# A change to a kernel

A Trainium2 kernel in Tile for eight cores. Each change is traced through the code before it is run; then its result is given, and at the end why.

## The inputs

From the reference program:

~~~python
kernel_name = 'mk_conv_preact_d1_conv_nchw96_1f175a'
_drawn_inputs = setup_float32
def setup_float32(seed: int = 0):
    np.random.seed(seed)
    _w = jnp.asarray
    def _rec_inputs():
        import jax
        import jax.numpy as jnp
        _gk = jax.random.key(0)
        x = -0.0002221 + 1 * jax.random.normal(jax.random.fold_in(_gk, 1), (4, 96, 256, 256), jnp.float32)
        return x
    x = _rec_inputs()
    def _L0_conv_setup():
        import jax, jax.numpy as jnp
        import numpy as np
        from jax import lax
        DIM = 96
        HID = int(DIM * 2.0)
        C2 = HID * 2
        P = 8
        B, H, W = (4, 256, 256)
        def _dwconv(x, w):
            return lax.conv_general_dilated(x, w, window_strides=(1, 1), padding='SAME', feature_group_count=x.shape[1], dimension_numbers=('NCHW', 'OIHW', 'NCHW'))
        key = jax.random.key(0)
        ks = jax.random.split(key, 7)
        x = jax.random.normal(ks[0], (B, DIM, H, W), dtype=jnp.float32)
        w_in = jax.random.normal(ks[1], (C2, DIM), dtype=jnp.float32) * (1.0 / np.sqrt(DIM))
        w_dw = jax.random.normal(ks[2], (C2, 1, 3, 3), dtype=jnp.float32) * (1.0 / 3.0)
        w_dw3 = jax.random.normal(ks[3], (HID, 1, 3, 3), dtype=jnp.float32) * (1.0 / 3.0)
        w_dw5 = jax.random.normal(ks[4], (HID, 1, 5, 5), dtype=jnp.float32) * (1.0 / 5.0)
        fft_filt = jnp.ones((C2, 1, 1, P, P // 2 + 1), dtype=jnp.float32)
        w_out = jax.random.normal(ks[5], (DIM, HID), dtype=jnp.float32) * (1.0 / np.sqrt(HID))
        return {'x': x, 'w_in': w_in, 'w_dw': w_dw, 'w_dw3': w_dw3, 'w_dw5': w_dw5, 'fft_filt': fft_filt, 'w_out': w_out}
    _L0_conv_all = _L0_conv_setup()
    _L0_conv_in = {k: v for k, v in _L0_conv_all.items() if k in ('w_in', 'w_dw', 'w_dw3', 'w_dw5', 'fft_filt', 'w_out', )}
    del _L0_conv_all
    return {
        "x": x,
        "L0_conv_w_in": _L0_conv_in["w_in"],
        "L0_conv_w_dw": _L0_conv_in["w_dw"],
        "L0_conv_w_dw3": _L0_conv_in["w_dw3"],
        "L0_conv_w_dw5": _L0_conv_in["w_dw5"],
        "L0_conv_fft_filt": _L0_conv_in["fft_filt"],
        "L0_conv_w_out": _L0_conv_in["w_out"],
    }
def setup_float32(seed=0):
    import zlib
    import numpy as np
    out = dict(_drawn_inputs(seed))
    spreads = {'L0_conv_fft_filt': (1.0, 0.2)}
    factors = {}
    for name, (base, spread) in spreads.items():
        noise = np.random.default_rng([zlib.crc32(name.encode()), seed]).standard_normal(out[name].shape)
        drawn = base * np.exp(spread * noise) if base else spread * noise
        out[name] = jnp.asarray(drawn.astype(out[name].dtype))
    for name, factor in factors.items():
        out[name] = (out[name] * factor).astype(out[name].dtype)
    return out
def setup_inputs():
    return {k: jnp.asarray(v).astype(jnp.bfloat16) for k, v in setup_float32(0).items()}
~~~

## The kernel

This version passes the check below. Parts that the changes do not touch are left out, as marked.

~~~python
import ml_dtypes
import numpy as np
def dft_basis():
    F=[];G=[]
    yy,xx=np.meshgrid(np.arange(8),np.arange(8),indexing='ij')
    seen=set()
    for ky in range(8):
        for kx in range(8):
            if (ky,kx) in seen: continue
            ny,nx=(-ky)%8,(-kx)%8
            seen.add((ky,kx)); seen.add((ny,nx))
            ph=2*np.pi*(ky*yy+kx*xx)/8
            if kx<=4: a=(ky,kx)
            else: a=(ny,nx)
            row=np.zeros((8,5))
            if a[1] in (0,4):
                row[a[0],a[1]]+=.5; row[(-a[0])%8,a[1]]+=.5
            else: row[a[0],a[1]]=1
            if (ky,kx)==(ny,nx):
                F.append(np.cos(ph).ravel()/8); G.append(row.ravel())
            else:
                F.append(np.cos(ph).ravel()*np.sqrt(2)/8); G.append(row.ravel())
                F.append(np.sin(ph).ravel()*np.sqrt(2)/8); G.append(row.ravel())
    return np.array(F),np.array(G)
F,SEL=dft_basis()
Fi=F.reshape(64,8,8)
def put(T,idx,h,r,c,v=1.0):
    T[idx,h*64:h*64+64]+=v*Fi[:,r,c]
def tabs():
    W0=np.zeros((128,49,128))
    for kx in range(2):
        for a in range(8):
            for b in range(8):
                col=kx*64+a*8+b
                for dr in range(-3,4):
                    for dc in range(-3,4):
                        r=4+a+dr; c=4+b+dc-8*kx
                        if 0<=r<16 and 0<=c<8: put(W0[col],(dr+3)*7+dc+3,r//8,r%8,c)
    top=np.zeros((32,105,128)); bot=np.zeros((32,105,128)); left=np.zeros((32,105,128)); right=np.zeros((32,105,128))
    for a in range(4):
        for b in range(8):
            for sr in range(-2,3):
                for ur in range(-1,2):
                    for dc in range(-3,4):
                        idx=((sr+2)*3+ur+1)*7+dc+3
                        c=4+b+dc
                        r=a+sr+ur
                        if a+sr>=0 and r>=0: put(top[a*8+b],idx,c//8,r,c%8)
                        r=4+a+sr+ur
                        if 4+a+sr<=7 and r<=7: put(bot[a*8+b],idx,c//8,r,c%8)
    for a in range(8):
        for b in range(4):
            for sc in range(-2,3):
                for uc in range(-1,2):
                    for dr in range(-3,4):
                        idx=((sc+2)*3+uc+1)*7+dr+3
                        r=4+a+dr
                        c=b+sc+uc
                        if b+sc>=0 and c>=0: put(left[a*4+b],idx,r//8,r%8,c)
                        c=4+b+sc+uc
                        if 4+b+sc<=7 and c<=7: put(right[a*4+b],idx,r//8,r%8,c)
    cor=np.zeros((4,16,225,128))
    for q in range(4):
        bt=q//2; rt=q%2
        for a in range(4):
            for b in range(4):
                ra=a+4*bt; cb=b+4*rt
                for sr in range(-2,3):
                    for sc in range(-2,3):
                        if not(0<=ra+sr<=7 and 0<=cb+sc<=7): continue
                        for ur in range(-1,2):
                            for uc in range(-1,2):
                                r=ra+sr+ur;c=cb+sc+uc
                                if 0<=r<=7 and 0<=c<=7:
                                    put(cor[q,a*4+b],((sr+2)*5+sc+2)*9+(ur+1)*3+uc+1,bt,r,c)
    return W0,top,bot,left,right,cor
def aggs():
    A49=np.zeros((225,49));AR=np.zeros((225,105));AC=np.zeros((225,105))
    E5=np.zeros((25,225));E9=np.zeros((9,225));E3=np.zeros((9,225))
    for sr in range(-2,3):
        for sc in range(-2,3):
            for ur in range(-1,2):
                for uc in range(-1,2):
                    t=((sr+2)*5+sc+2)*9+(ur+1)*3+uc+1
                    A49[t,(sr+ur+3)*7+sc+uc+3]=1
                    AR[t,((sr+2)*3+ur+1)*7+sc+uc+3]=1
                    AC[t,((sc+2)*3+uc+1)*7+sr+ur+3]=1
                    E5[(sr+2)*5+sc+2,t]=1
                    E9[(ur+1)*3+uc+1,t]=1
                    if abs(sr)<=1 and abs(sc)<=1: E3[(sr+1)*3+sc+1,t]=1
    return A49,AR,AC,E5,E9,E3
# ... lines 92 to 99 left out
BF = mybir.dt.bfloat16
F32 = mybir.dt.float32
I32 = mybir.dt.int32
ALU = mybir.AluOpType
ACTF = mybir.ActivationFunctionType
ET = mybir.EngineType
PSUM = bass.MemoryType.PSUM
AX = mybir.AxisListType
def input_shard_spec():
    return {
        "x": (("core_a", "core_b"), None, None, None),
        "L0_conv_w_dw3": ("hbm", None, None, None),
        "L0_conv_w_dw5": ("hbm", None, None, None),
    }
def _const(nc, arr, name):
    return nc.inline_tensor(np.ascontiguousarray(arr).astype(ml_dtypes.bfloat16), name=name)
def _route(arm, rank):
    base = arm.logical - arm.logical % 8
    phys = logical_to_physical_core_id(base + rank, arm.node_id_4, trn_type="TRN2")
    return PhysicalAddress.from_phys(phys, node_id=arm.node_id_4), phys
def _mask(arm, frm, to):
    base = arm.logical - arm.logical % 8
    phys = [logical_to_physical_core_id(base + r, arm.node_id_4, trn_type="TRN2") for r in (frm, to)]
    return get_dma_mask_from_physical(*phys)
def _count(arm, frm, to):
    return bin(_mask(arm, frm, to)).count("1")
def kernel(tc, ins, outs):
# ... lines 127 to 132 left out
    pid = nc.partition_id()
    hh = pid % 2
    bq = pid // 2
    kxq = pid // 4
    pq = bq % 2
    groups = [list(range(8))]
    T0, Ttop, Tbot, Tleft, Tright, Tcor = tabs()
    A49, AR, AC, E5, E9, E3 = aggs()
# ... lines 141 to 143 left out
    c_t0 = _const(nc, T0.transpose(1, 0, 2), "c_t0")
# ... lines 145 to 150 left out
    c_fbd = _const(nc, fbd, "c_fbd")
# ... lines 152 to 156 left out
    evn = [0]
    def evac(o, i):
        evn[0] += 1
        if evn[0] % 2:
            nc.scalar.copy(o, i)
        else:
            nc.vector.tensor_copy(o, i)
    with (
        tc.tile_pool(name="keep", bufs=1) as kp,
        tc.tile_pool(name="ps", bufs=1, space=PSUM) as pp,
        tc.tile_pool(name="dram", bufs=1, space=bass.MemoryType.DRAM) as dp,
    ):
        def bank(tag="m", bufs=4):
            return pp.tile([128, 512], F32, tag=tag, bufs=bufs, name=f"ps_{tag}")
        W0 = kp.tile([128, 4, 96, 64], BF, name="W0")
        wp = kp.tile([97, 3, 64], BF, name="wp")
        WO = [kp.tile([128, 3, 96], BF, name=f"WO{i}") for i in range(2)]
        FLR = kp.tile([96, 2, 256, 5], BF, name="FLR")
        landF = dp.tile([4, 96, 2048], BF, name="landF")
        setup = contextlib.ExitStack()
        up = setup.enter_context(tc.tile_pool(name="setup", bufs=1))
        Wf = up.tile([128, 4 * 192 * 48 + 16], BF, name="Wf")
        nc.gpsimd.memset(Wf[:, 4 * 192 * 48 :], 0.0)
        ident = up.tile([128, 128], BF, name="ident")
        nc.sync.dma_start(out=ident[:], in_=c_id[:, :])
        rs = up.tile([96, 1], F32, name="rs")
        xt = up.tile([97, 2, 32, 8, 8], BF, name="xt")
        xlr = up.tile([97, 2, 256, 8], BF, name="xlr")
        nc.vector.memset(xt[96:97], 1.0)
        nc.vector.memset(xlr[96:97], 1.0)
        nmean = up.tile([96, 1], F32, name="nmean")
        with tc.tile_pool(name="stat", bufs=1) as sp:
            cols = sp.tile([128, 2, 32], F32, name="cols")
            xs = [sp.tile([128, 12, 258], BF, name=f"xs{i}") for i in range(3)]
            for t in xs:
                nc.vector.memset(t[:, :, 256:258], 1.0)
            onesf = sp.tile([128, 128], F32, name="onesf")
            nc.vector.memset(onesf[:], 1.0)
            tmp = sp.tile([128, 2, 128], F32, name="tmp")
            wi = sp.tile([96, 2, 96], BF, name="wi")
            wd = sp.tile([96, 2, 9], BF, name="wd")
            ff = sp.tile([96, 2, 40], BF, name="ff")
# ... lines 199 to 206 left out
            w3 = sp.tile([96, 9], BF, name="w3")
            nc.scalar.dma_start(out=w3[:], in_=w_dw3[:, :, :, :].rearrange("c a i j -> c (a i j)"))
            w5 = sp.tile([96, 25], BF, name="w5")
            nc.scalar.dma_start(out=w5[:], in_=w_dw5[:, :, :, :].rearrange("c a i j -> c (a i j)"))
            e5 = sp.tile([25, 225], BF, name="e5")
            nc.scalar.dma_start(out=e5[:], in_=c_e5[:, :])
            e9 = sp.tile([9, 450], BF, name="e9")
            nc.scalar.dma_start(out=e9[:], in_=c_e9[:, :])
            sl = sp.tile([40, 128], BF, name="sl")
            nc.scalar.dma_start(out=sl[:], in_=c_sel[:, :])
            ag = [sp.tile([128, 259], BF, name="ag0"), sp.tile([97, 259], BF, name="ag1")]
            for t, (t0, tn) in enumerate(((0, 128), (128, 97))):
                nc.scalar.dma_start(out=ag[t][:], in_=c_ag[t0 : t0 + tn, :])
            fb = sp.tile([128, 128], BF, name="fb")
            nc.scalar.dma_start(out=fb[:], in_=c_fbd[:, :])
            for p in range(2):
                nc.scalar.dma_start(out=wi[:, p, :], in_=w_in[bass.ds(hh * 96 + 192 * p, 96), :])
            wo = sp.tile([96, 2, 96], BF, name="wo")
            nc.scalar.dma_start(out=wo[:, 0, :], in_=w_out[:, bass.ds(hh * 96, 96)])
            nc.scalar.dma_start(out=wo[:, 1, :], in_=w_out[:, bass.ds(96 - hh * 96, 96)])
            gs = sp.tile([96, 32], BF, name="gs")
# ... lines 228 to 259 left out
            st = sp.tile([128, 64], F32, name="st")
            nc.vector.tensor_copy(st[:], ps[:, 0:64])
            stp = up.tile([128, 64], F32, name="stp")
            with tc.collective(
                replica_groups=groups, shared_outs=[stp[:]], sems=1, alternate_barrier_sems=True
            ) as cc:
                for arm in tc.SwitchCoreId([ET.Pool], n=512):
# ... lines 267 to 271 left out
                    )
                    cc.wait_inc(cc.sems[0], _count(arm, rank ^ 1, rank), acquire=[stp[:]])
            nc.vector.tensor_tensor(st[:], st[:], stp[:], ALU.add)
            sel = sp.tile([96, 2, 32], F32, name="sel")
# ... lines 276 to 281 left out
            mom = sp.tile([96, 2], F32, name="mom")
# ... lines 283 to 285 left out
            msq = sp.tile([96, 1], F32, name="msq")
            nc.vector.tensor_tensor(msq[:], nmean[:], nmean[:], ALU.mult)
            var = sp.tile([96, 1], F32, name="var")
# ... lines 289 to 292 left out
            for p in range(2):
                ps = bank()
                nc.tensor.matmul(ps[0:96, 0:96], wi[:, p, :], ident[0:96, 0:96], start=True, stop=True)
                nc.vector.tensor_scalar(
# ... lines 297 to 299 left out
                    None,
                    ALU.mult,
                )
            mz = sp.tile([96, 128], BF, name="mz")
            nc.vector.memset(mz[:], 0.0)
            nc.vector.tensor_copy(mz[:, 96:97], nmean[:])
            ps = bank()
            nc.tensor.matmul(ps[:, 0:192], mz[:], wp[0:96].rearrange("q k c -> q (k c)"), start=True, stop=True)
            nc.vector.tensor_copy(wp[96:97].rearrange("q k c -> q (k c)"), ps[96:97, 0:192])
            gfl = sp.tile([128, 2, 96], F32, name="gfl")
            gfs = sp.tile([128, 96], F32, name="gfs")
            k49 = sp.tile([49, 2, 96], BF, name="k49")
            k49s = sp.tile([49, 96], BF, name="k49s")
            kRC = [sp.tile([105, 192], BF, name=f"kRC{i}") for i in range(2)]
            bpr = [sp.tile([128, 192], BF, name="bp0"), sp.tile([97, 192], BF, name="bp1")]
            wdT = sp.tile([9, 192], BF, name="wdT")
            ffT = sp.tile([40, 192], BF, name="ffT")
            w3T = sp.tile([9, 96], BF, name="w3T")
            w5T = sp.tile([25, 96], BF, name="w5T")
# ... lines 319 to 333 left out
            nc.tensor.matmul(ps[:, 0:192], sl[:], ffT[:], start=True, stop=True)
            nc.vector.tensor_copy(gfl[:].rearrange("p a c -> p (a c)"), ps[:, 0:192])
            nc.vector.tensor_copy(gfs[:].unsqueeze(1), gfl[:, bass.ds(pq, 1), :])
            for t, (t0, tn) in enumerate(((0, 128), (128, 97))):
# ... lines 338 to 342 left out
                s3 = sp.tile([128, 192], F32, name="s3")
                nc.vector.tensor_copy(s3[0:tn, :], p3[0:tn, 0:192])
                nc.vector.tensor_tensor(bpr[t][:], p5[0:tn, 0:192], s3[0:tn, :], ALU.mult)
            for dst, a0, an in ((k49[:].rearrange("t a c -> t (a c)"), 0, 49), (kRC[0][:], 49, 105), (kRC[1][:], 154, 105)):
                ps = bank()
                for t in range(2):
                    nc.tensor.matmul(ps[0:an, 0:192], ag[t][:, a0 : a0 + an], bpr[t][:], start=t == 0, stop=t == 1)
                nc.vector.tensor_copy(dst, ps[0:an, 0:192])
            nc.vector.tensor_copy(k49s[:].unsqueeze(1), k49[:, bass.ds(pq, 1), :])
            def build(n, nch, srcs, gf, dst):
                d = bank()
                for c in range(n):
                    for m, (tab, bas) in enumerate(srcs(c)):
                        nc.tensor.matmul(
                            d[:, nch * c : nch * c + nch], tab, bas, start=m == 0, stop=m == len(srcs(c)) - 1
                        )
                dg = sp.tile([128, 512], BF, name="dg", bufs=4)
                nc.vector.tensor_tensor(
                    dg[:, 0 : n * nch].rearrange("p (o c) -> p o c", o=n),
                    d[:, 0 : n * nch].rearrange("p (o c) -> p o c", o=n),
                    gf.unsqueeze(1).to_broadcast([128, n, nch]),
                    ALU.mult,
                )
                e = bank("c1", 4)
                nc.tensor.matmul(e[:, 0 : n * nch], fb[:], dg[:, 0 : n * nch], start=True, stop=True)
                nc.scalar.copy(
                    dst.rearrange("p a c o -> p a o c"),
                    e[:, 0 : n * nch].rearrange("p (o c) -> p o c", o=n).unsqueeze(1),
                )
            for c1 in range(0, 64, 20):
                nn = min(20, 64 - c1)
                t0t = sp.tile([49, 20, 128], BF, name="t0t", bufs=2)
                nc.sync.dma_start(out=t0t[:, 0:nn], in_=c_t0[:, bass.ds(64 * kxq + c1, nn), :])
                for c0 in range(0, nn, 5):
                    n = min(5, nn - c0)
                    build(
                        n,
                        96,
                        lambda c: [(t0t[:, c0 + c, :], k49s[:])],
                        gfs[:],
                        W0[:, bass.ds(bq, 1), :, c1 + c0 : c1 + c0 + n],
                    )
            def share(buf, view):
                with tc.collective(
                    replica_groups=groups, shared_outs=[buf], sems=1, alternate_barrier_sems=True
                ) as cc:
                    for arm in tc.SwitchCoreId([ET.Pool], n=512):
                        rank = arm.logical % 8
                        tot = 0
                        for d in range(1, 4):
                            peer = (rank + 2 * d) % 8
                            pa, ph = _route(arm, peer)
                            cc.remote_dma(
                                view(rank // 2),
                                view(rank // 2),
                                remote_sem=cc.sems[0],
                                pid=pa.pnc,
                                routing_id=pa.rid,
                                dma_engine_mask=_mask(arm, rank, peer),
                            )
                            tot += _count(arm, peer, rank)
                        cc.wait_inc(cc.sems[0], tot, acquire=[buf])
            share(W0[:], lambda b: W0[:, b].rearrange("p c o -> p (c o)"))
            Wf4 = Wf[:, 0 : 4 * 192 * 48].rearrange("p (a c o) -> p a c o", a=4, c=192)
            gfl2 = gfl[:].rearrange("p a c -> p (a c)")
            for sd in range(4):
                for c1 in (0, 16, 32):
                    if c1 < 32:
                        tef = sp.tile([105, 16, 128], BF, name="tef", bufs=2)
                        nc.sync.dma_start(out=tef[:], in_=c_te[sd, :, c1 : c1 + 16, :])
                    else:
                        tcf = [sp.tile([128, 16, 128], BF, name="tcf0"), sp.tile([97, 16, 128], BF, name="tcf1")]
                        for t, (t0, tn) in enumerate(((0, 128), (128, 97))):
                            nc.sync.dma_start(out=tcf[t][:], in_=c_tc[sd, t0 : t0 + tn])
                    for c0 in range(0, 16, 2):
                        build(
                            2,
                            192,
                            lambda c: [(tef[:, c0 + c, :], kRC[sd // 2][:])]
                            if c1 < 32
                            else [(tcf[t][:, c0 + c, :], bpr[t][:]) for t in range(2)],
                            gfl2,
                            Wf4[:, sd : sd + 1, :, c1 + c0 : c1 + c0 + 2],
                        )
            for e in range(2):
                xtr = sp.tile([96, 8, 256], BF, name="xtr", bufs=1)
                nc.sync.dma_start(out=xtr[:], in_=x[0, :, 248 * e : 248 * e + 8, :])
                nc.vector.tensor_copy(xlr[0:96, e, 0, 0:1], wp[0:96, 0, 0:1])
                nc.sync.dma_start(out=xlr[0:96, e], in_=x[0, :, :, 248 * e : 248 * e + 8])
                nc.vector.tensor_copy(
                    xt[0:96, e].rearrange("p j r c -> p r j c"), xtr[:].rearrange("p r (j c) -> p r j c", c=8)
                )
            for a in range(2):
                wo4 = sp.tile([96, 3, 4, 32], BF, name="wo4")
# ... lines 437 to 448 left out
        def gate(pool, p1, p2, dst, n):
            a = pool.tile([128, 512], BF, name="ga", bufs=2)
            nc.scalar.activation(a[:, 0:n], p1[:, 0:n], ACTF.Gelu)
            nc.vector.scalar_tensor_tensor(dst, p2[:, 0:n], 0.0, a[:, 0:n], ALU.max, ALU.mult)
        def gate2(pool, p1, p2, dst, n):
            a = pool.tile([128, 496], BF, name="ga", bufs=2)
            b = pool.tile([128, 496], BF, name="gb", bufs=2)
            nc.scalar.activation(a[:], p1[:, 0:n], ACTF.Gelu)
            nc.scalar.activation(b[:], p2[:, 0:n], ACTF.Relu)
            nc.vector.tensor_tensor(dst, a[:], b[:], ALU.mult)
        with tc.tile_pool(name="frame", bufs=1) as fp:
            GF = [[fp.tile([128, 31, 32], BF, name=f"GF{i}_{k}") for k in range(3)] for i in range(2)]
            for k in range(3):
                Yf = [fp.tile([128, 64, 32], BF, name=f"Yf{i}", bufs=1) for i in range(4)]
                for sd in range(4):
                    for j0 in range(0, 31, 8):
                        nj = min(8, 31 - j0)
                        ps = bank()
                        for jj in range(nj):
                            j = j0 + jj
                            if sd < 2:
                                stt = xt[:, sd, j : j + 2].rearrange("p h r c -> p (h r c)")
                            else:
                                stt = xlr[:, sd - 2, 8 * j : 8 * j + 16, :].rearrange("p r c -> p (r c)")
                            nc.tensor.matmul(ps[:, 64 * jj : 64 * jj + 64], stt, wp[:, k, :], start=True, stop=True)
                        evac(
                            Yf[sd][:, :, j0 : j0 + nj].rearrange("p c j -> p j c"),
                            ps[:, 0 : 64 * nj].rearrange("p (j c) -> p j c", c=64),
                        )
                for i in range(2):
                    PA = fp.tile([128, 32, 31], BF, name="PA", bufs=2)
                    for g in range(2):
                        b1 = [bank("c1", 4)[:, :], bank("c1", 4)[:, :]]
                        for v in range(2):
                            for c in range(16):
                                ch = 32 * g + 16 * v + c
                                for e in range(2):
                                    o0 = ((2 * i + e) * 192 + 96 * v + 32 * k + 16 * g + c) * 48
                                    nc.tensor.matmul(
                                        b1[v][64 * e : 64 * e + 64, 31 * c : 31 * c + 31],
                                        Wf[:, o0 : o0 + 64],
                                        Yf[2 * i + e][:, ch, 0:31],
                                        start=True,
                                        stop=True,
                                    )
                        gate(fp, b1[0], b1[1], PA[:, 16 * g : 16 * g + 16, :].rearrange("p c j -> p (c j)"), 496)
                    pf = PA[:].rearrange("p c j -> p (c j)")
                    nc.vector.tensor_scalar(pf, pf, 0.0, None, ALU.max)
                    nc.vector.transpose(GF[i][k][:], PA[:].rearrange("p c j -> p j c"))
            FP = fp.tile([96, 4096], BF, name="FP")
            FR = fp.tile([96, 4096], BF, name="FR")
            FPt = FP[:, 0:2048].rearrange("p (e r w) -> p e r w", e=2, r=4)
            FPl = FP[:, 2048:4096].rearrange("p (e r c) -> p e r c", e=2, c=4)
            nc.vector.memset(FPl[:, :, 0:8, :], 0.0)
# ... lines 503 to 538 left out
            with tc.collective(
                replica_groups=groups, shared_outs=[FR[:]], sems=1, alternate_barrier_sems=True
            ) as cc:
                for arm in tc.SwitchCoreId([ET.Pool], n=512):
# ... lines 543 to 545 left out
                    cc.remote_dma(
                        FR[:], FP[:], remote_sem=cc.sems[0], pid=pa.pnc, routing_id=pa.rid, dma_engine_mask=m
                    )
                    cc.wait_inc(cc.sems[0], _count(arm, rank ^ 1, rank), acquire=[FR[:]])
            FS = fp.tile([96, 2048], BF, name="FS")
# ... lines 551 to 562 left out
            nc.vector.tensor_tensor(FS[:], FS[:], FP[:, 0:2048], ALU.add)
            nc.vector.tensor_tensor(FS[:], FS[:], FR[:, 0:2048], ALU.add)
            with tc.collective(
                replica_groups=groups, shared_outs=[landF[:]], sems=1, alternate_barrier_sems=True
            ) as cc:
                for arm in tc.SwitchCoreId([ET.Pool, ET.SP], n=512):
                    rank = arm.logical % 8
                    if rank == 0:
                        cc.wait_entry_barrier(synchronizes=[])
                        cc.wait_inc(cc.sems[0], sum(_count(arm, r, 0) for r in (2, 4, 6)), acquire=[landF[:]])
                        for b in range(4):
                            for e, r0 in ((0, 252), (1, 0)):
                                src = FS[:] if b == 0 else landF[b]
                                nc.sync.dma_start(
                                    out=out[b, :, r0 : r0 + 4, :].rearrange("c r w -> c (r w)"),
                                    in_=src[:, 1024 * e : 1024 * e + 1024],
                                )
                    elif rank % 2:
                        cc.wait_entry_barrier(synchronizes=[])
                    else:
                        pa, ph = _route(arm, 0)
                        cc.remote_dma(
                            landF[rank // 2],
                            FS[:],
                            remote_sem=cc.sems[0],
                            pid=pa.pnc,
                            routing_id=pa.rid,
# ... lines 590 to 592 left out
        with tc.tile_pool(name="main", bufs=1) as mp:
            land = [dp.tile([8, 96, 4096], BF, name=f"land{g}") for g in range(8)]
            OG = [mp.tile([128, 62, 32], BF, name=f"OG{k}") for k in range(3)]
            SG = [mp.tile([128, 62, 32], BF, name=f"SG{k}") for k in range(3)]
            RG = [mp.tile([128, 62, 32], BF, name=f"RG{k}") for k in range(3)]
            ca = mp.tile([128, 64, 32], BF, name="ca")
            cb = mp.tile([128, 32, 32], BF, name="cb")
# ... lines 600 to 602 left out
            xtile = [mp.tile([97, 32, 16, 8], BF, name=f"xm{i}") for i in range(4)]
            for t in xtile:
                nc.scalar.dma_start(out=t[96:97].rearrange("p j r c -> p (j r c)"), in_=c_one[:, :])
            def store(fi, Fg):
                s, u = fi // 2, fi % 2
                for r in range(8):
                    src = Fg[:].rearrange("c r w -> c (r w)") if r == 0 else land[fi][r]
                    r0 = 16 * (4 * s + 2 * (r % 2) + u) - 4
                    a = 8 if r0 < 0 else 0
                    nc.gpsimd.dma_start(
                        out=out[r // 2, :, r0 + a : r0 + 16, :].rearrange("c r w -> c (r w)"),
                        in_=src[:, 256 * a : 4096],
                    )
            def swap():
                with tc.collective(
                    replica_groups=groups, shared_outs=[t[:] for t in RG], sems=1, alternate_barrier_sems=True
                ) as cc:
                    for arm in tc.SwitchCoreId([ET.Pool], n=512):
                        rank = arm.logical % 8
                        pa, ph = _route(arm, rank ^ 1)
                        for k in range(3):
# ... lines 624 to 630 left out
                            )
                        cc.wait_inc(cc.sems[0], 3 * _count(arm, rank ^ 1, rank), acquire=[t[:] for t in RG])
            def collect(s, Fq):
                with tc.collective(
                    replica_groups=groups,
# ... lines 636 to 638 left out
                ) as cc:
                    for arm in tc.SwitchCoreId([ET.Pool], n=512):
# ... lines 641 to 652 left out
                        else:
                            cc.wait_entry_barrier(synchronizes=[])
                            for u in range(2):
                                cc.wait_inc(
                                    cc.sems[u],
                                    sum(_count(arm, r, 0) for r in range(1, 8)),
# ... lines 659 to 662 left out
            for s in range(4):
                for i in range(4):
# ... lines 665 to 667 left out
                    for a in range(na):
                        if s == 0:
                            xg = mp.tile([96, 16, 256], BF, name="Fg", bufs=2)
                        else:
                            xg = mp.tile([96, 4, 256], BF, name="xg", bufs=2)
# ... lines 673 to 677 left out
                for k in range(3):
                    Y = mp.tile([128, 64, 4, 32], BF, name="Y", bufs=2)
# ... lines 680 to 695 left out
                    Y2 = [mp.tile([128, 32, 4, 32], BF, name=f"Y2{g}", bufs=1) for g in range(2)]
# ... lines 697 to 704 left out
                    P = mp.tile([128, 32, 124], BF, name="P", bufs=1)
# ... lines 706 to 728 left out
                for u in range(2):
                    Fg = mp.tile([96, 16, 256], BF, name="Fg", bufs=2)
# ... lines 731 to 774 left out
~~~

## The check

Each version is built for the chip and then run in the instruction-level simulator with its race detector on. The run must end, and the outputs must be finite and agree with the reference within bounds. A version can fail by a data race, a semaphore race, a deadlock, NaN or inf, wrong values, a read of memory that it has not written, or a refusal by the build. The simulator fills memory that was never written with NaN and refuses most reads of bytes that still belong to an earlier tile. Tile gives a tile its slot at its first write; tiles of one tag take their slots in the order in which the code first writes them, while other ready work may be reordered; a deadlock over slots is found when the kernel is built. The race detector takes semaphore waits and drains, with what follows from them, as order. Queue order serves between TensorE's matmuls and transposes, except in the row-tile case below; on another engine it does not order a compute instruction's write after an earlier compute instruction's read, whatever the distance. It also counts as data races, when nothing orders them, two engines on one PSUM bank and 32-partition quadrant, reads included; two matmuls from different row tiles of one tiling mode into one bank and quadrant; and two Pool instructions in which different Q7 cores both read or both write the same 16 partitions, the cores being counted from each operand's start partition. A wait on an engine's compute instruction covers its earlier compute instructions. Most reads of SBUF or PSUM bytes last written under another tensor's name are refused, padding included.

## Change 1, to the kernel above

~~~diff
--- before.py
+++ after.py
@@ -133,8 +133,6 @@
     pid = nc.partition_id()
     hh = pid % 2
     bq = pid // 2
-    kxq = pid // 4
-    pq = bq % 2
     groups = [list(range(8))]
     T0, Ttop, Tbot, Tleft, Tright, Tcor = tabs()
     A49, AR, AC, E5, E9, E3 = aggs()
@@ -175,8 +173,14 @@
         landF = dp.tile([4, 96, 2048], BF, name="landF")
         setup = contextlib.ExitStack()
         up = setup.enter_context(tc.tile_pool(name="setup", bufs=1))
-        Wf = up.tile([128, 4 * 192 * 48 + 16], BF, name="Wf")
-        nc.gpsimd.memset(Wf[:, 4 * 192 * 48 :], 0.0)
+        Wf = up.tile([128, 4 * 48 * 48 + 16], BF, name="Wf")
+        nc.gpsimd.memset(Wf[:, 4 * 48 * 48 :], 0.0)
+        wpF = up.tile([97, 4, 2, 24], BF, name="wpF")
+        Yf = up.tile([128, 4, 4, 48, 31], BF, name="Yf")
+        k49 = up.tile([49, 2, 96], BF, name="k49")
+        gfl = up.tile([128, 2, 96], F32, name="gfl")
+        fb = up.tile([128, 128], BF, name="fb")
+        nc.scalar.dma_start(out=fb[:], in_=c_fbd[:, :])
         ident = up.tile([128, 128], BF, name="ident")
         nc.sync.dma_start(out=ident[:], in_=c_id[:, :])
         rs = up.tile([96, 1], F32, name="rs")
@@ -217,8 +221,6 @@
             ag = [sp.tile([128, 259], BF, name="ag0"), sp.tile([97, 259], BF, name="ag1")]
             for t, (t0, tn) in enumerate(((0, 128), (128, 97))):
                 nc.scalar.dma_start(out=ag[t][:], in_=c_ag[t0 : t0 + tn, :])
-            fb = sp.tile([128, 128], BF, name="fb")
-            nc.scalar.dma_start(out=fb[:], in_=c_fbd[:, :])
             for p in range(2):
                 nc.scalar.dma_start(out=wi[:, p, :], in_=w_in[bass.ds(hh * 96 + 192 * p, 96), :])
             wo = sp.tile([96, 2, 96], BF, name="wo")
@@ -300,16 +302,22 @@
                     None,
                     ALU.mult,
                 )
+                nc.vector.tensor_scalar(
+                    wpF[0:96, :, p, :], ps[0:96, 0:96].rearrange("q (b c) -> q b c", b=4), rs[:], None, ALU.mult
+                )
             mz = sp.tile([96, 128], BF, name="mz")
             nc.vector.memset(mz[:], 0.0)
             nc.vector.tensor_copy(mz[:, 96:97], nmean[:])
             ps = bank()
             nc.tensor.matmul(ps[:, 0:192], mz[:], wp[0:96].rearrange("q k c -> q (k c)"), start=True, stop=True)
+            nc.tensor.matmul(
+                ps[:, 192:384], mz[:], wpF[0:96].rearrange("q b p c -> q (b p c)"), start=True, stop=True
+            )
             nc.vector.tensor_copy(wp[96:97].rearrange("q k c -> q (k c)"), ps[96:97, 0:192])
-            gfl = sp.tile([128, 2, 96], F32, name="gfl")
-            gfs = sp.tile([128, 96], F32, name="gfs")
-            k49 = sp.tile([49, 2, 96], BF, name="k49")
-            k49s = sp.tile([49, 96], BF, name="k49s")
+            nc.vector.tensor_copy(wpF[96:97].rearrange("q b p c -> q (b p c)"), ps[96:97, 192:384])
+            gfq = sp.tile([128, 2, 24], F32, name="gfq")
+            kRCq = [sp.tile([105, 2, 24], BF, name=f"kRCq{i}") for i in range(2)]
+            bpq = [sp.tile([128, 2, 24], BF, name="bpq0"), sp.tile([97, 2, 24], BF, name="bpq1")]
             kRC = [sp.tile([105, 192], BF, name=f"kRC{i}") for i in range(2)]
             bpr = [sp.tile([128, 192], BF, name="bp0"), sp.tile([97, 192], BF, name="bp1")]
             wdT = sp.tile([9, 192], BF, name="wdT")
@@ -333,7 +341,7 @@
             ps = bank()
             nc.tensor.matmul(ps[:, 0:192], sl[:], ffT[:], start=True, stop=True)
             nc.vector.tensor_copy(gfl[:].rearrange("p a c -> p (a c)"), ps[:, 0:192])
-            nc.vector.tensor_copy(gfs[:].unsqueeze(1), gfl[:, bass.ds(pq, 1), :])
+            nc.vector.tensor_copy(gfq[:], gfl[:, :, bass.ds(24 * bq, 24)])
             for t, (t0, tn) in enumerate(((0, 128), (128, 97))):
                 p3 = bank()
                 nc.tensor.matmul(p3[0:tn, 0:192], e9[:, t0 : t0 + tn], wdT[:], start=True, stop=True)
@@ -348,15 +356,18 @@
                 for t in range(2):
                     nc.tensor.matmul(ps[0:an, 0:192], ag[t][:, a0 : a0 + an], bpr[t][:], start=t == 0, stop=t == 1)
                 nc.vector.tensor_copy(dst, ps[0:an, 0:192])
-            nc.vector.tensor_copy(k49s[:].unsqueeze(1), k49[:, bass.ds(pq, 1), :])
-            def build(n, nch, srcs, gf, dst):
+            for dst, src in ((kRCq[0], kRC[0]), (kRCq[1], kRC[1]), (bpq[0], bpr[0]), (bpq[1], bpr[1])):
+                nc.vector.tensor_copy(
+                    dst[:], src[:].rearrange("t (a c) -> t a c", a=2)[:, :, bass.ds(24 * bq, 24)]
+                )
+            def build(pool, n, nch, srcs, gf, dst):
                 d = bank()
                 for c in range(n):
                     for m, (tab, bas) in enumerate(srcs(c)):
                         nc.tensor.matmul(
                             d[:, nch * c : nch * c + nch], tab, bas, start=m == 0, stop=m == len(srcs(c)) - 1
                         )
-                dg = sp.tile([128, 512], BF, name="dg", bufs=4)
+                dg = pool.tile([128, 480], BF, name="dg", bufs=4)
                 nc.vector.tensor_tensor(
                     dg[:, 0 : n * nch].rearrange("p (o c) -> p o c", o=n),
                     d[:, 0 : n * nch].rearrange("p (o c) -> p o c", o=n),
@@ -365,46 +376,37 @@
                 )
                 e = bank("c1", 4)
                 nc.tensor.matmul(e[:, 0 : n * nch], fb[:], dg[:, 0 : n * nch], start=True, stop=True)
-                nc.scalar.copy(
-                    dst.rearrange("p a c o -> p a o c"),
-                    e[:, 0 : n * nch].rearrange("p (o c) -> p o c", o=n).unsqueeze(1),
-                )
-            for c1 in range(0, 64, 20):
-                nn = min(20, 64 - c1)
-                t0t = sp.tile([49, 20, 128], BF, name="t0t", bufs=2)
-                nc.sync.dma_start(out=t0t[:, 0:nn], in_=c_t0[:, bass.ds(64 * kxq + c1, nn), :])
-                for c0 in range(0, nn, 5):
-                    n = min(5, nn - c0)
-                    build(
-                        n,
-                        96,
-                        lambda c: [(t0t[:, c0 + c, :], k49s[:])],
-                        gfs[:],
-                        W0[:, bass.ds(bq, 1), :, c1 + c0 : c1 + c0 + n],
+                nc.scalar.copy(dst.rearrange("p c o -> p o c"), e[:, 0 : n * nch].rearrange("p (o c) -> p o c", o=n))
+            for e in range(2):
+                xtr = sp.tile([96, 8, 256], BF, name="xtr", bufs=1)
+                nc.sync.dma_start(out=xtr[:], in_=x[0, :, 248 * e : 248 * e + 8, :])
+                nc.vector.tensor_copy(xlr[0:96, e, 0, 0:1], cols[0:96, 0, 20:21])
+                nc.sync.dma_start(out=xlr[0:96, e], in_=x[0, :, :, 248 * e : 248 * e + 8])
+                nc.vector.tensor_copy(
+                    xt[0:96, e].rearrange("p j r c -> p r j c"), xtr[:].rearrange("p r (j c) -> p r j c", c=8)
+                )
+            for sd in range(4):
+                for j0 in range(0, 31, 2):
+                    nj = min(2, 31 - j0)
+                    ps = bank()
+                    for jj in range(nj):
+                        j = j0 + jj
+                        if sd < 2:
+                            stt = xt[:, sd, j : j + 2].rearrange("p h r c -> p (h r c)")
+                        else:
+                            stt = xlr[:, sd - 2, 8 * j : 8 * j + 16, :].rearrange("p r c -> p (r c)")
+                        nc.tensor.matmul(
+                            ps[:, 192 * jj : 192 * jj + 192],
+                            stt,
+                            wpF[:].rearrange("q b p c -> q (b p c)"),
+                            start=True,
+                            stop=True,
+                        )
+                    evac(
+                        Yf[:, :, sd, :, j0 : j0 + nj],
+                        ps[:, 0 : 192 * nj].rearrange("p (j b c) -> p b c j", b=4, c=48),
                     )
-            def share(buf, view):
-                with tc.collective(
-                    replica_groups=groups, shared_outs=[buf], sems=1, alternate_barrier_sems=True
-                ) as cc:
-                    for arm in tc.SwitchCoreId([ET.Pool], n=512):
-                        rank = arm.logical % 8
-                        tot = 0
-                        for d in range(1, 4):
-                            peer = (rank + 2 * d) % 8
-                            pa, ph = _route(arm, peer)
-                            cc.remote_dma(
-                                view(rank // 2),
-                                view(rank // 2),
-                                remote_sem=cc.sems[0],
-                                pid=pa.pnc,
-                                routing_id=pa.rid,
-                                dma_engine_mask=_mask(arm, rank, peer),
-                            )
-                            tot += _count(arm, peer, rank)
-                        cc.wait_inc(cc.sems[0], tot, acquire=[buf])
-            share(W0[:], lambda b: W0[:, b].rearrange("p c o -> p (c o)"))
-            Wf4 = Wf[:, 0 : 4 * 192 * 48].rearrange("p (a c o) -> p a c o", a=4, c=192)
-            gfl2 = gfl[:].rearrange("p a c -> p (a c)")
+            Wf4 = Wf[:, 0 : 4 * 48 * 48].rearrange("p (a c o) -> p a c o", a=4, c=48)
             for sd in range(4):
                 for c1 in (0, 16, 32):
                     if c1 < 32:
@@ -414,24 +416,19 @@
                         tcf = [sp.tile([128, 16, 128], BF, name="tcf0"), sp.tile([97, 16, 128], BF, name="tcf1")]
                         for t, (t0, tn) in enumerate(((0, 128), (128, 97))):
                             nc.sync.dma_start(out=tcf[t][:], in_=c_tc[sd, t0 : t0 + tn])
-                    for c0 in range(0, 16, 2):
+                    for c0 in range(0, 16, 8):
                         build(
-                            2,
-                            192,
-                            lambda c: [(tef[:, c0 + c, :], kRC[sd // 2][:])]
+                            sp,
+                            8,
+                            48,
+                            lambda c: [(tef[:, c0 + c, :], kRCq[sd // 2][:].rearrange("t a c -> t (a c)"))]
                             if c1 < 32
-                            else [(tcf[t][:, c0 + c, :], bpr[t][:]) for t in range(2)],
-                            gfl2,
-                            Wf4[:, sd : sd + 1, :, c1 + c0 : c1 + c0 + 2],
+                            else [
+                                (tcf[t][:, c0 + c, :], bpq[t][:].rearrange("t a c -> t (a c)")) for t in range(2)
+                            ],
+                            gfq[:].rearrange("p a c -> p (a c)"),
+                            Wf4[:, sd, :, c1 + c0 : c1 + c0 + 8],
                         )
-            for e in range(2):
-                xtr = sp.tile([96, 8, 256], BF, name="xtr", bufs=1)
-                nc.sync.dma_start(out=xtr[:], in_=x[0, :, 248 * e : 248 * e + 8, :])
-                nc.vector.tensor_copy(xlr[0:96, e, 0, 0:1], wp[0:96, 0, 0:1])
-                nc.sync.dma_start(out=xlr[0:96, e], in_=x[0, :, :, 248 * e : 248 * e + 8])
-                nc.vector.tensor_copy(
-                    xt[0:96, e].rearrange("p j r c -> p r j c"), xtr[:].rearrange("p r (j c) -> p r j c", c=8)
-                )
             for a in range(2):
                 wo4 = sp.tile([96, 3, 4, 32], BF, name="wo4")
                 for q in range(4):
@@ -446,10 +443,6 @@
                         stop=True,
                     )
                     nc.vector.tensor_copy(WO[a][:, cb, :], ps[:, 0:96])
-        def gate(pool, p1, p2, dst, n):
-            a = pool.tile([128, 512], BF, name="ga", bufs=2)
-            nc.scalar.activation(a[:, 0:n], p1[:, 0:n], ACTF.Gelu)
-            nc.vector.scalar_tensor_tensor(dst, p2[:, 0:n], 0.0, a[:, 0:n], ALU.max, ALU.mult)
         def gate2(pool, p1, p2, dst, n):
             a = pool.tile([128, 496], BF, name="ga", bufs=2)
             b = pool.tile([128, 496], BF, name="gb", bufs=2)
@@ -457,46 +450,101 @@
             nc.scalar.activation(b[:], p2[:, 0:n], ACTF.Relu)
             nc.vector.tensor_tensor(dst, a[:], b[:], ALU.mult)
         with tc.tile_pool(name="frame", bufs=1) as fp:
-            GF = [[fp.tile([128, 31, 32], BF, name=f"GF{i}_{k}") for k in range(3)] for i in range(2)]
-            for k in range(3):
-                Yf = [fp.tile([128, 64, 32], BF, name=f"Yf{i}", bufs=1) for i in range(4)]
-                for sd in range(4):
-                    for j0 in range(0, 31, 8):
-                        nj = min(8, 31 - j0)
-                        ps = bank()
-                        for jj in range(nj):
-                            j = j0 + jj
-                            if sd < 2:
-                                stt = xt[:, sd, j : j + 2].rearrange("p h r c -> p (h r c)")
-                            else:
-                                stt = xlr[:, sd - 2, 8 * j : 8 * j + 16, :].rearrange("p r c -> p (r c)")
-                            nc.tensor.matmul(ps[:, 64 * jj : 64 * jj + 64], stt, wp[:, k, :], start=True, stop=True)
-                        evac(
-                            Yf[sd][:, :, j0 : j0 + nj].rearrange("p c j -> p j c"),
-                            ps[:, 0 : 64 * nj].rearrange("p (j c) -> p j c", c=64),
+            YR = fp.tile([128, 4, 4, 48, 31], BF, name="YR")
+            def spread(shared, dst, src):
+                with tc.collective(
+                    replica_groups=groups, shared_outs=shared, sems=1, alternate_barrier_sems=True
+                ) as cc:
+                    for arm in tc.SwitchCoreId([ET.Pool, ET.SP], n=512):
+                        rank = arm.logical % 8
+                        tot = 0
+                        for d in range(1, 4):
+                            peer = (rank + 2 * d) % 8
+                            pa, ph = _route(arm, peer)
+                            for o, i in zip(dst(rank // 2), src(peer // 2)):
+                                cc.remote_dma(
+                                    o,
+                                    i,
+                                    remote_sem=cc.sems[0],
+                                    pid=pa.pnc,
+                                    routing_id=pa.rid,
+                                    dma_engine_mask=_mask(arm, rank, peer),
+                                )
+                                tot += _count(arm, peer, rank)
+                        for o, i in zip(dst(rank // 2), src(rank // 2)):
+                            nc.sync.dma_start(out=o, in_=i)
+                        cc.wait_inc(cc.sems[0], tot, acquire=shared)
+            spread(
+                [YR[:]],
+                lambda b: [YR[:, b].rearrange("p s c j -> p (s c j)")],
+                lambda b: [Yf[:, b].rearrange("p s c j -> p (s c j)")],
+            )
+            for kx in range(2):
+                for c1 in range(0, 64, 10):
+                    nn = min(10, 64 - c1)
+                    t0t = fp.tile([49, 10, 128], BF, name="t0t", bufs=2)
+                    nc.sync.dma_start(out=t0t[:, 0:nn], in_=c_t0[:, 64 * kx + c1 : 64 * kx + c1 + nn, :])
+                    for p in range(2):
+                        for c0 in range(0, nn, 5):
+                            n = min(5, nn - c0)
+                            build(
+                                fp,
+                                n,
+                                96,
+                                lambda c: [(t0t[:, c0 + c, :], k49[:, p, :])],
+                                gfl[:, p, :],
+                                W0[:, 2 * kx + p, :, c1 + c0 : c1 + c0 + n],
+                            )
+            Z = up.tile([128, 4, 4, 48, 31], BF, name="Yf")
+            Zf = Z[:].rearrange("p a s c j -> p (a s c j)")
+            PA = [Zf[:, 2976 * i : 2976 * i + 2976].rearrange("p (b c j) -> p b c j", b=4, c=24) for i in range(2)]
+            PF = [Zf[:, 2976 * (2 + i) : 2976 * (3 + i)].rearrange("p (c j) -> p c j", c=96) for i in range(2)]
+            GF = [
+                [
+                    Zf[:, 12000 + 992 * (3 * i + k) : 12992 + 992 * (3 * i + k)].rearrange("p (j c) -> p j c", c=32)
+                    for k in range(3)
+                ]
+                for i in range(2)
+            ]
+            FS = Zf[0:96, 18000:20048]
+            for i in range(2):
+                for g in range(6):
+                    b1 = [bank("c1", 4), bank("c1", 4)]
+                    for v in range(2):
+                        for c in range(4):
+                            ch = 24 * v + 4 * g + c
+                            for e in range(2):
+                                o0 = ((2 * i + e) * 48 + ch) * 48
+                                nc.tensor.matmul(
+                                    b1[v][64 * e : 64 * e + 64, 124 * c : 124 * c + 124],
+                                    Wf[:, o0 : o0 + 64],
+                                    YR[:, :, 2 * i + e, ch, 0:31],
+                                    start=True,
+                                    stop=True,
+                                )
+                    a = fp.tile([128, 496], BF, name="ga", bufs=2)
+                    nc.scalar.activation(a[:], b1[0][:, 0:496], ACTF.Gelu)
+                    for c in range(4):
+                        nc.vector.scalar_tensor_tensor(
+                            PA[i][:, :, 4 * g + c, :],
+                            b1[1][:, 124 * c : 124 * c + 124].rearrange("p (b j) -> p b j", b=4),
+                            0.0,
+                            a[:, 124 * c : 124 * c + 124].rearrange("p (b j) -> p b j", b=4),
+                            ALU.max,
+                            ALU.mult,
                         )
-                for i in range(2):
-                    PA = fp.tile([128, 32, 31], BF, name="PA", bufs=2)
-                    for g in range(2):
-                        b1 = [bank("c1", 4)[:, :], bank("c1", 4)[:, :]]
-                        for v in range(2):
-                            for c in range(16):
-                                ch = 32 * g + 16 * v + c
-                                for e in range(2):
-                                    o0 = ((2 * i + e) * 192 + 96 * v + 32 * k + 16 * g + c) * 48
-                                    nc.tensor.matmul(
-                                        b1[v][64 * e : 64 * e + 64, 31 * c : 31 * c + 31],
-                                        Wf[:, o0 : o0 + 64],
-                                        Yf[2 * i + e][:, ch, 0:31],
-                                        start=True,
-                                        stop=True,
-                                    )
-                        gate(fp, b1[0], b1[1], PA[:, 16 * g : 16 * g + 16, :].rearrange("p c j -> p (c j)"), 496)
-                    pf = PA[:].rearrange("p c j -> p (c j)")
-                    nc.vector.tensor_scalar(pf, pf, 0.0, None, ALU.max)
-                    nc.vector.transpose(GF[i][k][:], PA[:].rearrange("p c j -> p j c"))
-            FP = fp.tile([96, 4096], BF, name="FP")
-            FR = fp.tile([96, 4096], BF, name="FR")
+                pf = Zf[:, 2976 * i : 2976 * i + 2976]
+                nc.vector.tensor_scalar(pf, pf, 0.0, None, ALU.max)
+            spread(
+                [Z[:]],
+                lambda b: [Zf[:, 2976 * (2 + i) + 744 * b : 2976 * (2 + i) + 744 * b + 744] for i in range(2)],
+                lambda b: [Zf[:, 2976 * i + 744 * b : 2976 * i + 744 * b + 744] for i in range(2)],
+            )
+            for i in range(2):
+                for k in range(3):
+                    nc.vector.transpose(GF[i][k], PF[i][:, 32 * k : 32 * k + 32, :].rearrange("p c j -> p j c"))
+            FP = up.tile([97, 2, 32, 8, 8], BF, name="xt")[0:96].rearrange("p a j r c -> p (a j r c)")
+            FR = up.tile([97, 2, 256, 8], BF, name="xlr")[0:96].rearrange("p a j c -> p (a j c)")
             FPt = FP[:, 0:2048].rearrange("p (e r w) -> p e r w", e=2, r=4)
             FPl = FP[:, 2048:4096].rearrange("p (e r c) -> p e r c", e=2, c=4)
             nc.vector.memset(FPl[:, :, 0:8, :], 0.0)
@@ -537,17 +585,16 @@
                     slot, c0 = ((1, 0), (0, 252))[e] if i == 0 else ((0, 0), (1, 252))[e]
                     evac(FPt[:, slot, :, c0 : c0 + 4], ps[0:96, 0:16].rearrange("p (r c) -> p r c", c=4))
             with tc.collective(
-                replica_groups=groups, shared_outs=[FR[:]], sems=1, alternate_barrier_sems=True
+                replica_groups=groups, shared_outs=[FR], sems=1, alternate_barrier_sems=True
             ) as cc:
                 for arm in tc.SwitchCoreId([ET.Pool], n=512):
                     rank = arm.logical % 8
                     pa, ph = _route(arm, rank ^ 1)
                     m = _mask(arm, rank, rank ^ 1)
                     cc.remote_dma(
-                        FR[:], FP[:], remote_sem=cc.sems[0], pid=pa.pnc, routing_id=pa.rid, dma_engine_mask=m
+                        FR, FP, remote_sem=cc.sems[0], pid=pa.pnc, routing_id=pa.rid, dma_engine_mask=m
                     )
-                    cc.wait_inc(cc.sems[0], _count(arm, rank ^ 1, rank), acquire=[FR[:]])
-            FS = fp.tile([96, 2048], BF, name="FS")
+                    cc.wait_inc(cc.sems[0], _count(arm, rank ^ 1, rank), acquire=[FR])
             for e, r0 in ((0, 252), (1, 0)):
                 nc.sync.dma_start(
                     out=FS[:, 1024 * e : 1024 * e + 1024], in_=x[0, :, r0 : r0 + 4, :].rearrange("c r w -> c (r w)")
@@ -560,8 +607,8 @@
                     FR[:, 2048 + 1024 * e : 3072 + 1024 * e].rearrange("p (r c) -> p r c", c=4),
                     ALU.add,
                 )
-            nc.vector.tensor_tensor(FS[:], FS[:], FP[:, 0:2048], ALU.add)
-            nc.vector.tensor_tensor(FS[:], FS[:], FR[:, 0:2048], ALU.add)
+            nc.vector.tensor_tensor(FS, FS, FP[:, 0:2048], ALU.add)
+            nc.vector.tensor_tensor(FS, FS, FR[:, 0:2048], ALU.add)
             with tc.collective(
                 replica_groups=groups, shared_outs=[landF[:]], sems=1, alternate_barrier_sems=True
             ) as cc:
@@ -572,7 +619,7 @@
                         cc.wait_inc(cc.sems[0], sum(_count(arm, r, 0) for r in (2, 4, 6)), acquire=[landF[:]])
                         for b in range(4):
                             for e, r0 in ((0, 252), (1, 0)):
-                                src = FS[:] if b == 0 else landF[b]
+                                src = FS if b == 0 else landF[b]
                                 nc.sync.dma_start(
                                     out=out[b, :, r0 : r0 + 4, :].rearrange("c r w -> c (r w)"),
                                     in_=src[:, 1024 * e : 1024 * e + 1024],
@@ -583,7 +630,7 @@
                         pa, ph = _route(arm, 0)
                         cc.remote_dma(
                             landF[rank // 2],
-                            FS[:],
+                            FS,
                             remote_sem=cc.sems[0],
                             pid=pa.pnc,
                             routing_id=pa.rid,
~~~

### Trace

1. Inventory.
- Header: `kxq`, `pq` go.
- Setup: `Wf` shrinks to 4*48*48+16; `wpF`, `Yf`, `k49`, `gfl`, `fb` now live in `up`.
- Stats: `wpF` gets its scaled rows and a bias row through columns 192:384 of one bank; `gfq`, `kRCq`, `bpq` are quarter slices at `24 * bq`.
- `build` takes a pool; `dg` becomes 480 wide.
- The shared W0 build and `share` go; the x edge loads move up; `Yf` is filled for 192 channels.
- `Wf` is built for 48 channels.
- Frame: `YR`, `spread` (new collective, used twice), the full W0 build, `Z` on tag `Yf`, views PA, PF, GF, FS; FP and FR take tags `xt` and `xlr`.
- Tail: `FR[:]`, `FP[:]`, `FS[:]` become views.

2. Channel order. `wpF[0:96, :, p, :]` receives `ps[0:96, 0:96]` as (b c), b=4, so cell (b,p,c) is channel 96p+24b+c. `gfq`, `kRCq` and `bpq` slice 24*bq inside each half of 96, so column a*24+c is the same channel for b=bq. Offset 72+24=96 is the last legal one. Row 96 comes from `mz` times `wpF[0:96]`. The second `start=True` in that bank clears bits, not data, as the Trainium skill's PSUM page states, so columns 0:192 survive. Orders agree.

3. Does every byte of `Yf` get written before it is sent? j0 runs 0, 2, ..., 30, with nj=1 at the last; width is 384, then 192. `ps` read as (j b c) with b=4, c=48 fits `Yf[:, :, sd, :, j0:j0+nj]`, shape [128,4,48,nj]. All j 0..30 are covered and no pad column exists any more. `stt` is [97,128]; row 96 of `xt` and `xlr` was memset to 1. For sd=2, j=30, rows 240:256 fit. Closed.

4. The moved loads: `tensor_copy(xlr[0:96, e, 0, 0:1], cols[0:96, 0, 20:21])` reads `cols` column 20. Its writers are in lines left out. `cols` holds 2*32 columns and `st` copies `ps[:, 0:64]`, 64 statistics, so a full `cols` is consistent, though the writer is not printed. The following DMA overwrites that element, so only its being written matters.

5. `Wf`. o0 peaks at (3*48+47)*48 = 9168; the 64-wide read ends at 9232 = 9216+16, exactly the tile. The last 16 are memset at `Wf[:, 4 * 48 * 48 :]`; `Wf4[:, sd, :, c1+c0 : +8]` with c1 in 0,16,32 and c0 in 0,8 fills o 0..47. Width in `build` is 8*48=384. The 16 surplus outputs are finite, as the next channel's columns are.

6. W0. The old quarter index was bq with kxq=bq//2, pq=bq%2; the new one is `2 * kx + p`. Each core builds all four. c1 = 0, 10, ..., 60; at 60 nn=4 and n=4; the first trip has n=5, 480 columns, equal to `dg`. `c_t0` indices reach 127. `fb`, `gfl` and `k49` outlive the stat pool because they moved to `up`. With every quarter local, removing `share` takes its own wait with it and leaves no unmet read.

7. First `spread`. A core with b sends `Yf[:, peer//2]` to `YR[:, b]` on the peer; the four destination blocks are three remote and one local, disjoint. tot is three counts for three arrivals. In the second use the zip yields two sends per peer and two counts. Does the local `nc.sync.dma_start(out=o, in_=i)` have an order before its readers? It is a DMA traced in each arm, in the same quantity per arm; the landF collective similarly issues `nc.sync` DMAs within rank 0's arms of [Pool, SP], and there those for b == 0 read `FS` written by VectorE. Tile creates the semaphores from tile accesses, so the matmul's read of `YR` waits for both that DMA and the `acquire`. Receivers are guarded by the collective's entry on `shared_outs`. Both uses occur on every core in the same order, so no arm waits for an absent sender.

8. `Z` reuses `Yf`'s slot. The first write is the PA gate, which must wait for the first spread's reads of `Yf`, remote sends included. Are such source reads followed? The send is `remote_dma(o, i, ...)` naming `Yf` as input, a tile access for the release; `Z`, of the same tag, takes the slot only after it. Peers write into PF only after the second entry, which comes after this core's own PA writes to `Z`. That closes it, with the bookkeeping of remote sends as the remaining dependence.

9. Regions in `Z` (23808 columns): PA 0:5952, PF 5952:11904, GF 12000:17952, FS 18000:20048. All disjoint. PA is [4,24,31]; g 0..5 and c 0..3 write all 24. `pf` is fully written before its in-place max, whose operands coincide exactly. The block sent is 24*31, landing at 744*b of PF, so PF's 96 channels are 24b+c and slices `32 * k` match the old k grouping. Partitions 0:128 are filled since e=0 and 1 write 64 each.

10. The new matmul: output [64,124], moving `YR[:, :, 2*i+e, ch, 0:31]`, [128,4,31], 124 elements in (b j) order. Four per bank gives 496 columns, within 512. The two e values are column tiles on different quadrants, not row tiles. The gate reads one PSUM operand, `b1[1]`, and one SBUF operand, `a`; legal for VectorE. Gelu takes v=0, max takes v=1, as before.

11. FP and FR. `xt[0:96]` flattens to 2*32*64=4096 and `xlr` to 2*256*8=4096. Their old readers are the `Yf` matmuls, finished well before. FR's first write is the collective, as it was. Consumers in partly omitted lines index views; the printed ones slice and rearrange them, which a view allows. `FS` is written by DMA before the adds, and `landF` reads `FS` as a view.

12. Space in frame: keep 55808; `up` about 84832 (`Wf` 18464, `Yf` 47616, `xt`+`xlr` 16384, the rest small); frame 47616+5120+3840+1984=58560. The total is about 199200 bytes against about 212,800, so about 13 KiB remain; the former frame sum was larger still, because `Wf` alone took 73760. The stat pool also loses `t0t` and others. PSUM keeps 4+4 banks.

13. Weighing. Indices, counts, regions and space agree. The riskiest new access is the gate's write to `Z` over bytes from which `Yf` is being sent, closed by the shared tag and `remote_dma` naming `Yf`; next come the local DMA into a shared output and column 20 of `cols`. No fault is shown, so the forecast is a pass, with residual risk of a race at the in-arm DMA.

Verdict before the run: it passes the check (chance of passing: 72 in 100).

### Result

The version passed the check.

## Why change 1 passed

A near version read memory that it had not written, or went out of bounds:

~~~text
concourse.bass_interp.WorkerFailure: Worker process crashed during simulation: 1 (exit code 1), 2 (exit code 1), 3 (exit code 1), 4 (exit code 1), 5 (exit code 1), 6 (exit code 1), 7 (exit code 1), 8 (exit code 1)
Worker 1 raised RuntimeError: Attempt to read data for sbuf tensor Yf_121 (id: 13) accessed memory that's partially uninitialized
(The other workers' errors are in this exception's `raised`, and on stderr.)
~~~

From that version to this one:

~~~diff
--- before.py
+++ after.py
@@ -177,5 +177,5 @@
         nc.gpsimd.memset(Wf[:, 4 * 48 * 48 :], 0.0)
         wpF = up.tile([97, 4, 2, 24], BF, name="wpF")
-        Yf = up.tile([128, 4, 4, 48, 32], BF, name="Yf")
+        Yf = up.tile([128, 4, 4, 48, 31], BF, name="Yf")
         k49 = up.tile([49, 2, 96], BF, name="k49")
         gfl = up.tile([128, 2, 96], F32, name="gfl")
@@ -451,5 +451,5 @@
             nc.vector.tensor_tensor(dst, a[:], b[:], ALU.mult)
         with tc.tile_pool(name="frame", bufs=1) as fp:
-            YR = fp.tile([128, 4, 4, 48, 32], BF, name="YR")
+            YR = fp.tile([128, 4, 4, 48, 31], BF, name="YR")
             def spread(shared, dst, src):
                 with tc.collective(
@@ -496,5 +496,5 @@
                                 W0[:, 2 * kx + p, :, c1 + c0 : c1 + c0 + n],
                             )
-            Z = up.tile([128, 4, 4, 48, 32], BF, name="Yf")
+            Z = up.tile([128, 4, 4, 48, 31], BF, name="Yf")
             Zf = Z[:].rearrange("p a s c j -> p (a s c j)")
             PA = [Zf[:, 2976 * i : 2976 * i + 2976].rearrange("p (b c j) -> p b c j", b=4, c=24) for i in range(2)]
~~~

The easiest place to break was the first `spread`. It sends whole blocks, `Yf[:, b].rearrange("p s c j -> p (s c j)")`, so each element of a block must have been written, whether or not a matmul later uses it.

The writer is `evac` into `Yf[:, :, sd, :, j0 : j0 + nj]`. With `range(0, 31, 2)` and `nj = min(2, 31 - j0)` it covers j 0 to 30 and nothing else. The line that keeps the send right is `Yf = up.tile([128, 4, 4, 48, 31], BF, name="Yf")`: the tile ends where the writes end, and a block is 4*48*31 = 5952 written elements per partition. `YR` has the same width, so both sides of the send match.

The near version made both, and `Z`, 32 wide. A block was then 6144 elements, 192 of them (column 31) never written. Its message names `Yf_121` as "partially uninitialized"; the printed code reads that tile only through the `remote_dma` and the local `nc.sync.dma_start` of such blocks, though the message does not say which of the two it was. `Z` also carries the name `Yf`, but the flat ranges that the printed code takes from it are the same in both versions.

The earlier kernel also had 32-wide `Yf` tiles with only 31 columns written, but there the reader was `Yf[2 * i + e][:, ch, 0:31]`, which skipped the pad.

The rule, that unwritten bytes may as a rule not be read, comes from the stated check and the message.

On a chip. No chip run of this version is shown, and a pass in the simulator leaves that open.

The trace in hindsight. The forecast was right. Step 3 decided it: it ran j0 to 30, found all 31 columns written, and noted "no pad column exists any more", which is exactly what the near version lacked. Step 13 ranked the gate's write to `Z` as the riskiest access instead of the whole-block send. Step 4 rested on left-out writers of `cols`, and steps 7 and 8 on Tile tracking the in-arm DMA and the sends' reads of `Yf`; the pass settles those for the simulator only.

To carry over. When a change replaces reads of a tile's used columns by a transfer of whole flattened blocks, check that the writing loop covers the full declared width, padding included.
